# A change to a kernel

A Trainium2 kernel in raw Bass. Each change is traced through the code before it is run; then its result is given, and at the end why.

## The inputs

From the reference program:

~~~python
kernel_name = 'mk_adaln_attn_ffn_d2_seqx_r4_dc7b98'
~~~

The reference program's inputs, by name, type and shape:

~~~text
x: float32 [2, 1024, 256]
condB_tauraws: float32 [2]
cond_256: float32 [2, 64]
condB_bn2: float32 [2]
cond_1024: float32 [2, 256]
itok_B_0_2: int32 [2]
condB_zX: float32 [2]
condB_zY: float32 [2]
condB_zR: float32 [2]
itok_B_0_7: int32 [2]
L0_cond_tau_ctx: float32 []
L0_cond_Wg: float32 [256, 512]
L0_cond_bg: float32 [256]
L0_cond_Wn1: float32 [64, 256]
L0_cond_bn1: float32 [64]
L0_cond_Wsoma: float32 [256, 256]
L0_cond_bsoma: float32 [256]
L0_cond_Wtemp: float32 [256, 256]
L0_cond_btemp: float32 [256]
L0_cond_Wout: float32 [256, 256]
L0_cond_gamma: float32 [256]
L0_cond_beta: float32 [256]
L0_attn_ln1_w: float32 [256]
L0_attn_ln1_b: float32 [256]
L0_attn_in_proj_w: float32 [1160, 256]
L0_attn_conv_w: float32 [640, 4]
L0_attn_conv_b: float32 [640]
L0_attn_dt_bias: float32 [8]
L0_attn_A_log: float32 [8]
L0_attn_D: float32 [8]
L0_attn_norm_w: float32 [512]
L0_attn_out_proj_w: float32 [256, 512]
L0_attn_ln2_w: float32 [256]
L0_attn_ln2_b: float32 [256]
L0_attn_mlp_w1: float32 [1024, 256]
L0_attn_mlp_b1: float32 [1024]
L0_attn_mlp_w2: float32 [256, 1024]
L0_attn_mlp_b2: float32 [256]
L0_cond2_W1: float32 [256, 64]
L0_cond2_b1: float32 [64]
L0_cond2_v: float32 [64]
L0_ffn_keys: float32 [16, 256]
L0_ffn_w1: float32 [16, 1024, 256]
L0_ffn_b1: float32 [16, 1024]
L0_ffn_w2: float32 [16, 256, 1024]
L0_ffn_b2: float32 [16, 256]
L0_ffn_rw: float32 [16, 256]
L0_ffn_rb: float32 [16]
L1_attn_Wq: float32 [256, 256]
L1_attn_Wk: float32 [256, 256]
L1_attn_Wv: float32 [256, 256]
L1_attn_Wo: float32 [256, 256]
L1_attn_lambda_q1: float32 [32]
L1_attn_lambda_k1: float32 [32]
L1_attn_lambda_q2: float32 [32]
L1_attn_lambda_k2: float32 [32]
L1_attn_gamma: float32 [64]
L1_cond2_weight: float32 [8, 256, 256]
L1_cond2_bias: float32 [8, 256]
L1_ffn_wg: float32 [256, 8]
L1_ffn_w1: float32 [8, 256, 1024]
L1_ffn_b1: float32 [8, 1024]
L1_ffn_w2: float32 [8, 1024, 256]
L1_ffn_b2: float32 [8, 256]
~~~

## The kernel

This version passes the check below. Parts that the changes do not touch are left out, as marked.

~~~python
from contextlib import ExitStack
import numpy as np
import concourse.bass as bass
from concourse import mybir
F32 = mybir.dt.float32
I32 = mybir.dt.int32
U32 = mybir.dt.uint32
BF16 = mybir.dt.bfloat16
F32R = mybir.dt.float32r
ALU = mybir.AluOpType
ACT = mybir.ActivationFunctionType
AX = mybir.AxisListType
STAGE = "y"
B, T, E = 2, 1024, 256
N = B * T
P = 128
NT = N // P
TB = T // P
# ... lines 19 to 21 left out
HID = 64
DI, NH, DS, HD = 512, 8, 64, 64
CB = 5
FF = 1024
FB = FF // P
# ... lines 27 to 32 left out
COLS = [("bg", 2), ("bn1", 1), ("bsoma", 2), ("btemp", 2), ("blend", 4), ("wn2", 2), ("ln1w", 2), ("ln1b", 2),
        ("convw", 20), ("convb", 5), ("normw", 4), ("ln2w", 2), ("ln2b", 2), ("mlpb1", 8), ("c2b1", 1), ("c2v", 1),
# ... lines 35 to 77 left out
def cond_phase(nc, k):
    ps, c = k.ps, k.col
    with ExitStack() as ctx:
        def sb(name, shape, dt=F32):
            return ctx.enter_context(nc.sbuf_tensor(name, shape, dt))
# ... lines 83 to 101 left out
        def _(sp):
# ... lines 103 to 115 left out
            sp.dma_start(k.wop[:, :, :], k.d["wop"]).then_inc(k.s_wB, 16)
# ... lines 117 to 172 left out
        def _(act):
# ... lines 174 to 178 left out
            def evac(g, out, func, bias, m=P):
                act.wait_ge(k.c_mm, g + 1)
                nc.scalar.activation(out, ps[0:m, g % 8, :], func, bias=bias).then_inc(k.c_evac, 1)
# ... lines 182 to 195 left out
            for r in range(2):
                act.wait_ge(k.c_var, r + 1)
                nc.scalar.activation(rstd[:, :], mv[:, :, 1], ACT.Sqrt, bias=k.eps[:, 0:1]).then_inc(k.c_sd, 1)
        @block.vector
        def _(dve):
            then = chain(k, dve, "dve")
            nc.vector.memset(k.eps[:, :], EPS).then_inc(k.c_init, 1)
# ... lines 203 to 218 left out
            for b in range(B):
                tok = slice(b * T, (b + 1) * T)
                for f in range(EB):
                    nc.vector.tensor_tensor_scan(ctxT[:, f, tok], alpha[:, 2:3].to_broadcast([P, T]), xT[:, f, tok],
# ... lines 223 to 228 left out
            for b in range(B):
# ... lines 230 to 234 left out
                for f in (1, 0):
                    for d in range(2):
                        then(nc.vector.scalar_tensor_tensor(modT[:, d, f, tok], modT[:, d, 0, tok], 0.5,
                                                            gatT[:, f, tok], ALU.add, ALU.mult))
                        then(nc.vector.tensor_tensor_scan(modT[:, d, f, tok], alpha[:, d:d + 1].to_broadcast([P, T]),
# ... lines 240 to 275 left out
        def _(pool):
            pool.wait_ge(k.s_rows, 16)
            for q in range(4):
                r = k.res0[:, 4 * q:4 * q + 4, :]
                pool.wait_ge(k.c_norm, 4 * (q + 1))
                nc.gpsimd.tensor_tensor(r, r, k.row("gamma", 0, E).unsqueeze(1).to_broadcast([P, 4, E]),
                                        ALU.mult).then_inc(k.c_aff, 1)
                pool.wait_ge(k.c_aff, 2 * q + 1)
                nc.gpsimd.tensor_tensor(r, r, k.row("beta", 0, E).unsqueeze(1).to_broadcast([P, 4, E]),
# ... lines 285 to 292 left out
def transpose_phase(nc, k, src, dst, wname, bname, s):
    with nc.Block() as block:
# ... lines 295 to 302 left out
        def evacuate(eng, which):
            for g in range(which, NW * EB, 2):
# ... lines 305 to 309 left out
                elif bname is None:
                    if which:
                        nc.vector.tensor_scalar(out, k.ps[:, g, :], k.col(wname, f), None, ALU.mult)
                    else:
                        nc.scalar.activation(out, k.ps[:, g, :], ACT.Copy, scale=k.col(wname, f))
                elif which:
                    nc.vector.tensor_scalar(out, k.ps[:, g, :], k.col(wname, f), k.col(bname, f), ALU.mult, ALU.add)
                else:
                    nc.scalar.activation(out, k.ps[:, g, :], ACT.Identity, bias=k.col(bname, f),
                                         scale=k.col(wname, f))
# ... lines 320 to 325 left out
def inproj_phase(nc, k):
    ps = k.ps
    with ExitStack() as ctx:
        def sb(name, shape, dt=F32):
            return ctx.enter_context(nc.sbuf_tensor(name, shape, dt))
# ... lines 331 to 335 left out
        def _(pe):
            for i in range(NT):
                for j in range(EB):
                    last = nc.tensor.matmul(ps[:, DT, i * NH:(i + 1) * NH], k.hT[:, j, i * P:(i + 1) * P],
                                            k.win[:, j, 2 * DI + 2 * DS:], start=(i == 0 and j == 0),
                                            stop=(j == EB - 1), skip_group_check=True)
            last.then_inc(k.i_dt, 1)
            for g in range(CB * NW):
# ... lines 344 to 346 left out
                for j in range(EB):
                    last = nc.tensor.matmul(ps[:, g % 7, :], k.win[:, j, DI + cb * P:DI + (cb + 1) * P],
# ... lines 349 to 354 left out
                             skip_group_check=True).then_inc(k.i_cs, 1)
        @block.scalar
        def _(act):
            then = chain(k, act, "act")
            nc.scalar.activation(k.expA[:, :], k.row("alog", 0, NH), ACT.Exp).then_inc(k.i_expA, 1)
            act.wait_ge(k.i_abs, 1)
            then(nc.scalar.activation(z[:, 1, :], z[:, 1, :], ACT.Exp))
            nc.scalar.activation(z[:, 2, :], z[:, 1, :], ACT.Ln, bias=1.0).then_inc(k.i_ln, 1)
            for g in range(CB * NW):
                cb, w = g // NW, g % NW
                act.wait_ge(k.i_mm, g + 1)
                if cb >= 2 and w == 0:
                    act.wait_ge(k.i_conv, cb - 1)
                if g == 0:
                    act.wait_ge(k.i_pad, 1)
                at = 3 + (w % 2) * W
                nc.scalar.copy(pre[:, cb % 2, w // 2, at:at + W], ps[:, g % 7, :]).then_inc(k.i_evac, 1)
                if w == NW - 1 and cb >= 1:
                    act.wait_ge(k.i_conv, cb)
                    nc.scalar.activation(k.post[:, cb - 1, :], k.post[:, cb - 1, :], ACT.Silu).then_inc(k.i_silu, 1)
            act.wait_ge(k.i_conv, CB)
            nc.scalar.activation(k.post[:, CB - 1, :], k.post[:, CB - 1, :], ACT.Silu).then_inc(k.i_silu, 1)
            act.wait_ge(k.i_cs, 1)
            nc.scalar.activation(k.ecs[:, :], ps[:, DT, 0:P], ACT.Exp)
            nc.scalar.activation(k.etot[:, :], ps[0:DS, DT, P:2 * P], ACT.Exp)
        @block.vector
        def _(dve):
            then = chain(k, dve, "dve")
            nc.vector.memset(pre[:, :, :, 0:3], 0.0).then_inc(k.i_pad, 1)
            dve.wait_ge(k.i_dt, 1)
            heads = "p (i h) -> p i h"
            then(nc.vector.tensor_tensor(z[:, 0, :].rearrange(heads, h=NH), ps[:, DT, 0:P].rearrange(heads, h=NH),
                                         k.row("dtb", 0, NH).unsqueeze(1).to_broadcast([P, NT, NH]), ALU.add))
            then(nc.vector.tensor_scalar(z[:, 1, :], z[:, 0, :], -1.0, None, ALU.mult))
            nc.vector.tensor_tensor(z[:, 1, :], z[:, 0, :], z[:, 1, :], ALU.min).then_inc(k.i_abs, 1)
            dve.wait_ge(k.i_ln, 1)
            then(nc.vector.tensor_scalar(z[:, 3, :], z[:, 1, :], 1.0, -1.0, ALU.add, ALU.add))
            then(nc.vector.tensor_scalar(k.dt[:, :], z[:, 3, :], 0.0, None, ALU.is_equal))
            then(nc.vector.tensor_tensor(z[:, 3, :], z[:, 3, :], k.dt[:, :], ALU.add))
            then(nc.vector.tensor_tensor(z[:, 2, :], z[:, 2, :], k.dt[:, :], ALU.add))
            then(nc.vector.reciprocal(z[:, 3, :], z[:, 3, :]))
            then(nc.vector.tensor_tensor(z[:, 2, :], z[:, 2, :], z[:, 3, :], ALU.mult))
            then(nc.vector.tensor_tensor(z[:, 2, :], z[:, 2, :], z[:, 1, :], ALU.mult))
            then(nc.vector.scalar_tensor_tensor(k.dt[:, :], z[:, 0, :], 0.0, z[:, 2, :], ALU.max,
                                                ALU.add))
            nc.vector.tensor_scalar(z[:, 0, :], k.dt[:, :], -1.0, None, ALU.mult).then_inc(k.i_sp, 1)
            dve.wait_ge(k.i_sp, 1)
            dve.wait_ge(k.i_expA, 1)
            nc.vector.tensor_tensor(k.dtA[:, :].rearrange(heads, h=NH), z[:, 0, :].rearrange(heads, h=NH),
                                    k.expA[:, :].unsqueeze(1).to_broadcast([P, NT, NH]), ALU.mult).then_inc(k.i_dtA, 1)
            for cb in range(CB):
                dve.wait_ge(k.i_evac, NW * (cb + 1))
                out = k.post[:, cb, :].rearrange("p (b t) -> p b t", b=B)
                then(nc.vector.tensor_scalar(out, pre[:, cb % 2, :, 3:], k.col("convw", 4 * cb + 3),
                                             k.col("convb", cb), ALU.mult, ALU.add))
                for q in (2, 1, 0):
                    last = nc.vector.scalar_tensor_tensor(out, pre[:, cb % 2, :, q:q + T],
                                                          k.col("convw", 4 * cb + q), out, ALU.mult, ALU.add)
                    if q:
                        then(last)
                last.then_inc(k.i_conv, 1)
        @block.sync
        def _(sp):
            sp.wait_ge(k.i_silu, CB)
            sp.dma_start(k.CT[:, :], k.post[DS:2 * DS, CB - 1, :]).then_inc(k.s_ct, 16)
            sp.wait_ge(k.s_ct, 16)
def ssd_phase(nc, k):
    ps = k.ps
    Z, XT, BC, SEG, YD, YO, S = 0, 1, 2, 3, 5, 6, 7
# ... lines 424 to 429 stand in the diff
        xdt = sb("xdt", [P, 2, DI])
        xdd = sb("xdd", [P, 2, DI])
        Bt = sb("Bt", [P, 2, DS])
        cbm = sb("cbm", [P, P])
        G = sb("G", [P, NH, P])
        Ex = sb("Ex", [P, NH, P])
        M = sb("M", [P, 2, NH, P])
        y = sb("y", [P, 2, DI])
        h = sb("h", [DS, DI])
        hd = sb("hd", [DS, DI])
        sq = sb("sq", [P, DI])
        ss = sb("ss", [P, NT])
        yo = sb("yo", [P, DI])
        def heads(ap):
            return ap.rearrange("p (h w) -> p h w", h=NH)
        def per_head(t, i, p=P, w=HD):
            return t[0:p, i * NH:(i + 1) * NH].unsqueeze(2).to_broadcast([p, NH, w])
        def off(i):
            return i - i // TB
        block = ctx.enter_context(nc.Block())
        @block.tensor
        def _(pe):
            def prepare(i):
                tok = slice(i * P, (i + 1) * P)
                if i:
                    pe.wait_ge(k.m_xst, i)
                for f in range(4):
                    last = nc.tensor.transpose(ps[:, XT, f * P:(f + 1) * P], k.post[:, f, tok], k.const("ident"))
                last.then_inc(k.m_xt, 1)
                if i:
                    pe.wait_ge(k.m_bcu, 2 * i)
                nc.tensor.transpose(ps[:, BC, 0:DS], k.post[0:DS, 4, tok], k.const("ident", 0, DS)[0:DS, :])
                nc.tensor.matmul(ps[:, BC, P:2 * P], k.post[0:DS, 4, tok], k.CT[:, tok], start=True,
                                 stop=True).then_inc(k.m_bc, 1)
                pe.wait_ge(k.m_G, i + 1)
                if i:
                    pe.wait_ge(k.m_E, i)
                for q in range(NH):
                    last = nc.tensor.matmul(ps[:, SEG + q // 4, (q % 4) * P:(q % 4 + 1) * P], G[:, q, :],
                                            k.const("le"), start=(q % 4 == 0), stop=True, skip_group_check=True)
                last.then_inc(k.m_seg, 1)
                if i:
                    pe.wait_ge(k.m_sz, i)
                for j in range(EB):
                    last = nc.tensor.matmul(ps[:, Z, :], k.hT[:, j, tok], k.win[:, j, 0:DI], start=(j == 0),
                                            stop=(j == EB - 1))
                last.then_inc(k.m_z, 1)
            def combine(i):
                c = i % TB
                pe.wait_ge(k.m_M, i + 1)
                pe.wait_ge(k.m_xdt, i + 1)
                if i:
                    pe.wait_ge(k.m_y2, i)
                for q in range(NH):
                    last = nc.tensor.matmul(ps[:, YD, q * HD:(q + 1) * HD], M[:, i % 2, q, :],
                                            xdt[:, i % 2, q * HD:(q + 1) * HD], start=(q == 0), stop=True,
                                            skip_group_check=True)
                last.then_inc(k.m_yd, 1)
                if c:
                    pe.wait_ge(k.m_h, i - i // TB)
                    if off(i) > 1:
                        pe.wait_ge(k.m_y1, off(i) - 1)
                    nc.tensor.matmul(ps[:, YO, :], k.CT[:, i * P:(i + 1) * P], h[:, :], start=True,
                                     stop=True).then_inc(k.m_yo, 1)
                if c < TB - 1:
                    pe.wait_ge(k.m_xdd, i + 1)
                    if i:
                        pe.wait_ge(k.m_h, i - i // TB)
                    nc.tensor.matmul(ps[0:DS, S, :], Bt[:, i % 2, :], xdd[:, i % 2, :], start=True,
                                     stop=True).then_inc(k.m_S, 1)
            prepare(0)
            for i in range(NT):
                if i + 1 < NT:
                    prepare(i + 1)
                combine(i)
        @block.scalar
        def _(act):
            def square(i):
                act.wait_ge(k.m_yg, i + 1)
                nc.scalar.activation(sq[:, :], k.yg(i), ACT.Square, accum_out=ss[:, i:i + 1]).then_inc(k.m_ss, 1)
                act.wait_ge(k.m_ss, i + 1)
            for i in range(NT):
                act.wait_ge(k.m_xt, i + 1)
                if i >= 2:
                    act.wait_ge(k.m_xD, i - 1)
                    act.wait_ge(k.m_xdt, i - 1)
                nc.scalar.copy(xst[:, i % 2, :], ps[:, XT, :]).then_inc(k.m_xst, 1)
                act.wait_ge(k.m_seg, i + 1)
                if i:
                    act.wait_ge(k.m_M, i)
                    act.wait_ge(k.m_xdd, i)
# ... lines 521 to 534 stand in the diff
                if i:
                    pool.wait_ge(k.m_seg, i)
                nc.gpsimd.tensor_tensor(G[:, :, :], k.const("gt").unsqueeze(1).to_broadcast([P, NH, P]),
                                        per_head(k.dtA, i, w=P), ALU.mult).then_inc(k.m_G, 1)
                pool.wait_ge(k.m_xst, i + 1)
                if i >= 2:
                    pool.wait_ge(k.m_xdd, i - 1)
                    pool.wait_ge(k.m_yd, i - 1)
                nc.gpsimd.tensor_tensor(heads(xdt[:, i % 2, :]), heads(xst[:, i % 2, :]), per_head(k.dt, i),
                                        ALU.mult).then_inc(k.m_xdt, 1)
                if i >= 2:
                    pool.wait_ge(k.m_y2, i - 1)
# ... lines 547 to 552 stand in the diff
            def prepare(i):
                dve.wait_ge(k.m_bc, i + 1)
                if i >= 2:
                    dve.wait_ge(k.m_S, i - 1 - (i - 1) // TB)
                nc.vector.tensor_copy(Bt[:, i % 2, :], ps[:, BC, 0:DS]).then_inc(k.m_bcu, 1)
                if i:
                    dve.wait_ge(k.m_M, i)
                nc.vector.tensor_tensor(cbm[:, :], ps[:, BC, P:2 * P], k.const("le"), ALU.mult).then_inc(k.m_bcu, 1)
                dve.wait_ge(k.m_bcu, 2 * i + 2)
                dve.wait_ge(k.m_E, i + 1)
                if i >= 2:
# ... lines 564 to 572 stand in the diff
                dve.wait_ge(k.m_xD, i + 1)
                nc.vector.tensor_tensor(yi, ps[:, YD, :], xD[:, i % 2, :], ALU.add).then_inc(k.m_y2, 1)
                dve.wait_ge(k.m_y2, i + 1)
                if c:
                    dve.wait_ge(k.m_yo, off(i))
                    nc.vector.tensor_tensor(heads(yo[:, :]), heads(ps[:, YO, :]), per_head(k.ecs, i),
                                            ALU.mult).then_inc(k.m_y1, 1)
                    dve.wait_ge(k.m_y1, off(i))
                    then(nc.vector.tensor_tensor(yi, yi, yo[:, :], ALU.add))
                if c == 0:
                    dve.wait_ge(k.m_S, i - i // TB + 1)
                    nc.vector.tensor_copy(h[:, :], ps[0:DS, S, :]).then_inc(k.m_h, 1)
                elif c < TB - 1:
                    then(nc.vector.tensor_tensor(heads(hd[:, :]), heads(h[:, :]), per_head(k.etot, i, p=DS),
                                                 ALU.mult))
                    dve.wait_ge(k.m_S, i - i // TB + 1)
                    nc.vector.tensor_tensor(h[:, :], hd[:, :], ps[0:DS, S, :], ALU.add).then_inc(k.m_h, 1)
# ... lines 590 to 596 stand in the diff
                    prepare(i + 1)
                combine(i)
def outproj_phase(nc, k):
    ps = k.ps
    with ExitStack() as ctx:
        def sb(name, shape, dt=F32):
            return ctx.enter_context(nc.sbuf_tensor(name, shape, dt))
        ygT = sb("ygT", [P, 3, 4, P])
        stats = sb("stats2", [P, NT, 6])
        mv = sb("mv2", [P, NT, 2])
        rstd = sb("rstd2", [P, NT])
        TR, OUT = 0, 4
        block = ctx.enter_context(nc.Block())
        @block.sync
        def _(sp):
            sp.dma_start(k.mw1[:, :, :], k.d["mw1"]).then_inc(k.s_mw, 16)
            sp.dma_start(k.mw2[:, :, :], k.d["mw2"]).then_inc(k.s_mw, 16)
        @block.tensor
        def _(pe):
            def turn(i):
                if i >= 4:
                    pe.wait_ge(k.o_evac, i - 3)
                for f in range(4):
                    last = nc.tensor.transpose(ps[:, TR + i % 4, f * P:(f + 1) * P], k.yg(i)[:, f * P:(f + 1) * P],
                                               k.const("ident"))
                last.then_inc(k.o_tr, 1)
            turn(0)
            turn(1)
            for i in range(NT):
                if i + 2 < NT:
                    turn(i + 2)
                pe.wait_ge(k.o_evac, i + 1)
                if i >= 4:
                    pe.wait_ge(k.o_x, i - 3)
                for f in range(4):
                    last = nc.tensor.matmul(ps[:, OUT + i % 4, 0:E], ygT[:, i % 3, f, :], k.wop[:, f, :],
                                            start=(f == 0), stop=(f == 3))
                last.then_inc(k.o_mm, 1)
        @block.scalar
        def _(act):
            for i in range(NT):
                act.wait_ge(k.o_tr, i + 1)
                if i >= 3:
                    act.wait_ge(k.o_mm, i - 2)
                nc.scalar.copy(ygT[:, i % 3, :, :], ps[:, TR + i % 4, :].rearrange("p (f t) -> p f t", f=4)
                               ).then_inc(k.o_evac, 1)
            act.wait_ge(k.o_var, 1)
            nc.scalar.activation(rstd[:, :], mv[:, :, 1], ACT.Sqrt, bias=k.eps[:, 0:1]).then_inc(k.o_sd, 1)
        @block.vector
        def _(dve):
            then = chain(k, dve, "dve")
            then(nc.vector.reciprocal(k.rms[:, :], k.rms[:, :]))
            for i in range(NT):
                dve.wait_ge(k.o_mm, i + 1)
                nc.vector.scalar_tensor_tensor(k.res0[:, i, :], ps[:, OUT + i % 4, 0:E], k.rms[:, i:i + 1],
                                               k.res0[:, i, :], ALU.mult, ALU.add).then_inc(k.o_x, 1)
                dve.wait_ge(k.o_x, i + 1)
                then(nc.vector.bn_stats(stats[:, i, :], k.res0[:, i, :]))
                last = nc.vector.bn_aggr(mv[:, i, :], stats[:, i, :])
            last.then_inc(k.o_var, 1)
            dve.wait_ge(k.o_sd, 1)
            then(nc.vector.reciprocal(rstd[:, :], rstd[:, :]))
            for i in range(NT):
                nc.vector.tensor_scalar(k.hn[:, i, :], k.res0[:, i, :], mv[:, i, 0:1], rstd[:, i:i + 1],
                                        ALU.subtract, ALU.mult)
        @block.gpsimd
        def _(pool):
            for q in range(4):
                pool.wait_ge(k.o_x, 4 * (q + 1))
# ... lines 666 to 668 left out
                nc.gpsimd.tensor_tensor(xs, xs, k.row("mlpb2", 0, E).unsqueeze(1).to_broadcast([P, 4, E]), ALU.add)
def mlp_phase(nc, k):
    ps = k.ps
    with ExitStack() as ctx:
# ... lines 673 to 702 left out
        def _(act):
            for w in range(NW):
                for f in range(FB):
# ... lines 706 to 708 left out
                    nc.scalar.activation(hid[:, w % 2, f, :], ps[:, (w * FB + f) % 4, :], ACT.Gelu,
                                         bias=k.col("mlpb1", f)).then_inc(k.p_act, 1)
# ... lines 711 to 716 left out
def pool_phase(nc, k):
    ps = k.ps
    A, ROW, MISC, UU = 0, 2, 4, 5
    PO = (6, 7, 0, 1)
    with ExitStack() as ctx:
        def sb(name, shape, dt=F32):
            return ctx.enter_context(nc.sbuf_tensor(name, shape, dt))
# ... lines 724 to 731 left out
        D = sb("D", [P, B, TB, P])
# ... lines 733 to 736 left out
        mx = sb("mx", [P, TB])
        mxd = sb("mxd", [8, TB])
        mxc = sb("mxc", [8, B])
        e8 = sb("e8", [P, B, TB, 8])
        ex = sb("ex", [P, B, TB])
        wt = sb("wt", [8, B, TB, P])
# ... lines 743 to 751 left out
        def _(pe):
# ... lines 753 to 766 left out
            for i in range(NT):
                last = nc.tensor.matmul(ps[:, MISC, i:i + 1], aT[:, i * P:(i + 1) * P], k.col("c2v", 0)[0:HID],
                                        start=(i == 0), stop=True, skip_group_check=True)
            last.then_inc(k.q_col, 1)
            for b in range(B):
# ... lines 772 to 774 left out
                for c in range(TB):
                    last = nc.tensor.matmul(ps[0:8, UU, 0:E + 1], e8[:, b, c, :], k.X[:, b * TB + c, :],
                                            start=(c == 0), stop=(c == TB - 1))
                last.then_inc(k.q_sum, 1)
            for b in range(B):
                pe.wait_ge(k.q_U, b + 1)
                pe.wait_ge(k.q_D, b + 1)
                for c in range(TB):
                    i = b * TB + c
# ... lines 784 to 789 left out
        def _(act):
            then = chain(k, act, "act")
            for w in range(NW):
                act.wait_ge(k.q_a, w + 1)
                nc.scalar.activation(aT[:, w * W:(w + 1) * W], ps[0:HID, A + w % 2, :], ACT.Tanh,
                                     bias=k.col("c2b1", 0)[0:HID]).then_inc(k.q_tanh, 1)
# ... lines 796 to 798 left out
            for b in range(B):
                act.wait_ge(k.q_ex, b + 1)
                nc.scalar.activation(ex[:, b, :], ex[:, b, :], ACT.Exp).then_inc(k.q_exp, 1)
                act.wait_ge(k.q_dex, b + 1)
                for c in range(TB):
                    last = nc.scalar.activation(D[:, b, c, :], D[:, b, c, :], ACT.Exp,
                                                bias=scol[:, b * TB + c:b * TB + c + 1])
                nc.scalar.activation(wt[:, b, :, :], wt[:, b, :, :], ACT.Exp, bias=mxc[:, b:b + 1]).then_inc(k.q_D, 1)
        @block.vector
        def _(dve):
            then = chain(k, dve, "dve")
            nc.vector.tensor_scalar(vb[:, :], k.const("ones")[0:HID], k.col("c2v", 0)[0:HID], None,
# ... lines 811 to 827 left out
            for b in range(B):
                dve.wait_ge(k.q_srow, 2 * (b + 1))
                s = srow[:, b * T:(b + 1) * T]
                then(nc.vector.tensor_reduce(mx[:, :], s.rearrange("p (c t) -> p c t", c=TB), AX.X, ALU.max))
                nc.vector.tensor_tensor(ex[:, b, :], scol[:, b * TB:(b + 1) * TB], mx[:, :],
# ... lines 833 to 836 left out
                nc.vector.tensor_tensor(e8[:, b, :, :], k.const("delta8", 0, 64).rearrange("p (c q) -> p c q", c=8),
                                        ex[:, b, :].unsqueeze(2).to_broadcast([P, TB, 8]), ALU.mult).then_inc(k.q_e8, 1)
# ... lines 839 to 846 left out
                rows = negm[:, :].rearrange("p (c t) -> p c t", c=TB)
                then(nc.vector.tensor_tensor(D[:, b, :, :], rows, pen[:, :].unsqueeze(1).to_broadcast([P, TB, P]),
                                             ALU.add))
                nc.vector.tensor_tensor(wt[:, b, :, :], rows[0:8], pbl[:, :].unsqueeze(2).to_broadcast([8, TB, P]),
                                        ALU.add).then_inc(k.q_dex, 1)
                cb = cnt[:, b * TB:(b + 1) * TB]
                then(nc.vector.tensor_scalar(srev[:, 0:TB], k.const("cntp", 0, TB), -1.0, T + 1.0, ALU.mult, ALU.add))
                then(nc.vector.tensor_scalar(srev[:, TB:2 * TB], k.const("cntp", 0, TB), 0.0, T - 1.0, ALU.mult,
                                             ALU.add))
                blend(cb, (k.const("cntp", 0, TB), srev[:, 0:TB], srev[:, TB:2 * TB]), b)
# ... lines 857 to 867 left out
def route_phase(nc, k):
    ps = k.ps
    KK, LG, TR, CNT, BO = 0, 1, 2, 6, 7
    with ExitStack() as ctx:
        def sb(name, shape, dt=F32):
            return ctx.enter_context(nc.sbuf_tensor(name, shape, dt))
# ... lines 874 to 933 left out
        def _(dve):
# ... lines 935 to 941 left out
            then(nc.vector.tensor_tensor(lg[:, :, :], ps[:, LG, 0:NT * E0].rearrange("p (i e) -> p i e", e=E0),
                                         rb[:, :].unsqueeze(1).to_broadcast([P, NT, E0]), ALU.add))
# ... lines 944 to 948 left out
            nc.vector.tensor_tensor(w4[:, :, :], v8[:, :, 0:TOPK], v8[:, :, 0:1].to_broadcast([P, NT, TOPK]),
# ... lines 950 to 955 left out
            then(nc.vector.tensor_tensor(w4[:, :, :], w4[:, :, :], den[:, :].unsqueeze(2).to_broadcast([P, NT, TOPK]),
                                         ALU.mult))
            then(nc.vector.memset(wd[:, :, :], 0.0))
            for q in range(TOPK):
                wide = lambda ap: ap.to_broadcast([P, NT, E0])
                then(nc.vector.tensor_tensor(oh[:, :, :], k.const("iota", 0, E0).unsqueeze(1).to_broadcast([P, NT, E0]),
# ... lines 962 to 980 left out
            then(nc.vector.tensor_tensor(pm, nj[:, 2:3, :].to_broadcast([1, E0, E0]),
                                         iota.unsqueeze(2).to_broadcast([1, E0, E0]), ALU.is_equal))
            pick = big[:, 0:E0 * E0].rearrange("p (s e) -> p s e", e=E0)
            def permute(out, values):
                then(nc.vector.tensor_tensor(pick, pm, values.to_broadcast([1, E0, E0]), ALU.mult))
# ... lines 986 to 994 left out
            then(nc.vector.tensor_tensor(a[:, :, :], a[:, :, :], iota[:, 0:NB].unsqueeze(1).to_broadcast([1, E0, NB]),
                                         ALU.mult))
            for e in range(E0):
                then(nc.vector.tensor_tensor(eq[:, e], rk[:, e:e + 1, :].to_broadcast([1, NB, NB]),
                                             iota[:, 0:NB].unsqueeze(2).to_broadcast([1, NB, NB]), ALU.is_equal))
                then(nc.vector.tensor_tensor(eq[:, e], eq[:, e], a[:, e:e + 1, :].to_broadcast([1, NB, NB]), ALU.mult))
# ... lines 1001 to 1026 left out
def experts_phase(nc, k):
    ps = k.ps
    with ExitStack() as ctx:
        def sb(name, shape, dt=F32):
            return ctx.enter_context(nc.sbuf_tensor(name, shape, dt))
# ... lines 1032 to 1116 left out
        def _(act):
# ... lines 1118 to 1123 left out
            def job(n, q, blk, p, sel):
                act.wait_ge(k.e_split, p * 6 + (3 * q + 9))
                for f in range(FB):
# ... lines 1127 to 1129 left out
                    nc.scalar.activation(hid[:, f, :], ps[:, f // 2, (f % 2) * JOB:(f % 2 + 1) * JOB], ACT.Gelu,
                                         bias=b1[q][:, f:f + 1]).then_inc(k.e_act, 1)
# ... lines 1132 to 1165 left out
def laplace_phase(nc, k):
    ps = k.ps
    with ExitStack() as ctx:
        def sb(name, shape, dt=F32):
            return ctx.enter_context(nc.sbuf_tensor(name, shape, dt))
# ... lines 1171 to 1210 left out
        def _(act):
            for w in range(NW):
                for f in range(EB):
# ... lines 1214 to 1216 left out
                    for s in range(4):
                        r = slice(32 * s, 32 * s + 32)
                        last = nc.scalar.activation(k.qT[r, 4 * f + s, w * W:(w + 1) * W],
                                                    ps[r, (Q + EB * w + f) % 8, :], ACT.Copy, scale=32.0 ** -0.5)
# ... lines 1221 to 1255 left out
HEADS = 4
UNITS = NT * HEADS
def attention_phase(nc, k):
    ps = k.ps
    TR, PV = 4, 6
    with ExitStack() as ctx:
        def sb(name, shape, dt=F32):
            return ctx.enter_context(nc.sbuf_tensor(name, shape, dt))
# ... lines 1264 to 1274 left out
        def unit(n):
            i, h = n // HEADS, n % HEADS
            return i, i % TB, h
# ... lines 1278 to 1280 left out
        at, first = 0, []
        for n in range(UNITS):
            first.append(at)
            at += len(groups(n))
        first.append(at)
# ... lines 1286 to 1290 left out
        def _(pe):
# ... lines 1292 to 1306 left out
            def turn(n):
                pe.wait_ge(k.a_d, n + 1)
                for g, blks in enumerate(groups(n)):
                    if first[n] + g >= 2:
                        pe.wait_ge(k.a_ev, first[n] + g - 1)
                    for j in blks:
                        last = nc.tensor.transpose(ps[:, TR + (first[n] + g) % 2, (j % 4) * P:(j % 4 + 1) * P],
                                                   pr[:, n % 3, 0, j * P:(j + 1) * P], k.const("ident"))
                    last.then_inc(k.a_tr, 1)
            def product(n):
# ... lines 1317 to 1319 left out
                for g, blks in enumerate(groups(n)):
                    pe.wait_ge(k.a_ev, first[n] + g + 1)
# ... lines 1322 to 1337 left out
        def _(act):
            act.wait_ge(k.a_lam, 1)
            nc.scalar.activation(lam[:, 64:66], lam[:, 64:66], ACT.Exp).then_inc(k.a_lexp, 1)
            def turn(n):
                for g, blks in enumerate(groups(n)):
                    act.wait_ge(k.a_tr, first[n] + g + 1)
                    if n >= 2 and g == 0:
                        act.wait_ge(k.a_pv, n - 1)
                    nc.scalar.copy(dT[:, n % 2, blks[0]:blks[-1] + 1, :],
                                   ps[:, TR + (first[n] + g) % 2, 0:len(blks) * P].rearrange("p (j t) -> p j t", t=P)
                                   ).then_inc(k.a_ev, 1)
            def exponentials(n, u):
                wide = (unit(n)[1] + 1) * P
                act.wait_ge(k.a_max, 2 * n + u + 1)
                if n >= 3 and u == 0:
                    act.wait_ge(k.a_tr, first[n - 2])
                nc.scalar.activation(pr[:, n % 3, u, 0:wide], half(n, u, wide), ACT.Exp, bias=nmax[:, n % 2, u:u + 1],
# ... lines 1355 to 1363 left out
        def _(dve):
# ... lines 1365 to 1390 left out
            def collect(i):
                dve.wait_ge(k.a_pv, HEADS * (i + 1))
                then(nc.vector.reciprocal(rc[:, :], sums[:, 0, HEADS * i:HEADS * (i + 1)]))
                heads = k.att[:, i, :].rearrange("p (h d) -> p h d", h=HEADS)
                nc.vector.tensor_tensor(heads, ps[:, PV + i % 2, 0:E].rearrange("p (h d) -> p h d", h=HEADS),
                                        rc[:, :].unsqueeze(2).to_broadcast([P, HEADS, 64]),
# ... lines 1397 to 1411 left out
def attention_norm_phase(nc, k):
    with nc.Block() as block:
        @block.scalar
        def _(act):
            nc.scalar.activation(k.ms[:, :, :], k.ms[:, :, :], ACT.Sqrt, bias=k.eps[:, 0:1],
                                 scale=1.0 / 64).then_inc(k.n_sd, 1)
        @block.vector
        def _(dve):
# ... lines 1420 to 1423 left out
            heads = k.att[:, :, :].rearrange("p i (h d) -> p (i h) d", h=HEADS)
            scale = k.ms[:, :, :].rearrange("p i h -> p (i h)").unsqueeze(2).to_broadcast([P, NT * HEADS, 64])
            half = NT * HEADS // 2
            nc.vector.tensor_tensor(heads[:, 0:half], heads[:, 0:half], scale[:, 0:half], ALU.mult).then_inc(k.n_1, 1)
        @block.gpsimd
        def _(pool):
            pool.wait_ge(k.n_1, 1)
            heads = k.att[:, :, :].rearrange("p i (h d) -> p (i h) d", h=HEADS)
            scale = k.ms[:, :, :].rearrange("p i h -> p (i h)").unsqueeze(2).to_broadcast([P, NT * HEADS, 64])
            half = NT * HEADS // 2
            nc.gpsimd.tensor_tensor(heads[:, half:], heads[:, half:], scale[:, half:], ALU.mult)
# ... lines 1435 to 1454 left out
def subject_phase(nc, k):
    ps = k.ps
    with ExitStack() as ctx:
        def sb(name, shape, dt=F32):
            return ctx.enter_context(nc.sbuf_tensor(name, shape, dt))
# ... lines 1460 to 1478 left out
        def _(sp):
# ... lines 1480 to 1487 left out
            sp.dma_start(k.xs.rearrange("(p q) e -> p q e", p=P),
                         zero[:, :].unsqueeze(1).to_broadcast([P, ST, E])).then_inc(k.s_xz, 16)
# ... lines 1490 to 1521 left out
        def _(act):
            for w in range(NW):
                for f in range(EB):
                    act.wait_ge(k.u_mm, EB * w + f + 1)
                    nc.scalar.activation(cT[:, f, w * W:(w + 1) * W], ps[:, EB * w + f, :], ACT.Identity,
                                         bias=bs[:, w // 2, f:f + 1]).then_inc(k.u_c, 1)
# ... lines 1528 to 1534 left out
        def _(dve):
# ... lines 1536 to 1546 left out
            nc.vector.tensor_tensor(lg[:, :, :], lg[:, :, :], v8[:, :, 0:1].to_broadcast(wide),
                                    ALU.subtract).then_inc(k.u_sub, 1)
            then(nc.vector.tensor_copy(ix[:, :], i8[:, :, 0]))
            nc.vector.tensor_tensor(oh[:, :, :], k.const("iota", 0, E1).unsqueeze(1).to_broadcast(wide),
                                    ix[:, :].unsqueeze(2).to_broadcast(wide), ALU.is_equal).then_inc(k.u_oh, 1)
# ... lines 1552 to 1572 left out
    ps = k.ps
# ... lines 1574 to 1621 left out
def capacity_phase(nc, k):
    ps = k.ps
    chunks = [(0, P), (P, P), (2 * P, CAP - 2 * P)]
    NC = len(chunks)
    with ExitStack() as ctx:
# ... lines 1627 to 1675 left out
        def _(act):
            for e in range(E1):
                for f in range(FB):
# ... lines 1679 to 1681 left out
                    nc.scalar.activation(hid[:, e % 2, f, :], ps[:, (e * FB + f) % 4, 0:CAP], ACT.Relu,
                                         bias=k.col("b1b", e * FB + f)).then_inc(k.f_act, 1)
# ... lines 1684 to 1702 left out
        @block.vector
        def _(dve):
            for i in range(NT):
                dve.wait_ge(k.s_take[i], 16)
                nc.vector.scalar_tensor_tensor(g[:, i, :], g[:, i, :], k.gate[:, i:i + 1], k.X[:, i, 0:E], ALU.mult,
                                               ALU.add).then_inc(k.g_x, 1)
        @block.sync
        def _(sp):
            out = k.d["out"].rearrange("(i p) e -> p i e", p=P)
            for q in range(4):
                sp.wait_ge(k.g_x, 4 * (q + 1))
                sp.dma_start(out[:, 4 * q:4 * q + 4, :], g[:, 4 * q:4 * q + 4, :]).then_inc(k.s_out, 16)
            sp.wait_ge(k.s_out, 64)
def dump_phase(nc, k, src):
    with nc.Block() as block:
        @block.sync
        def _(sp):
            sp.dma_start(k.d["out"].rearrange("(i p) e -> p i e", p=P), src).then_inc(k.s_out, 16)
            sp.wait_ge(k.s_out, 16)
def taken(nc):
    def take(names):
        handles = [nc.alloc_semaphore(name) for name in names.split()]
        take.handles += handles
        return handles
    take.handles = []
    return take
def network(nc, d):
    class Shared:
        pass
    k = Shared()
    k.d = d
    with ExitStack() as ctx:
        def sb(name, shape, dt=F32):
            return ctx.enter_context(nc.sbuf_tensor(name, shape, dt))
        k.cols = sb("cols", [P, NCOL])
        k.rows = sb("rows", [P, NROW])
        k.consts = sb("consts", [P, NCONST])
        k.win = sb("win", [P, EB, 1160])
        k.wop = sb("wop", [P, 4, E])
        k.c2w = sb("c2w", [P, EB, HID])
        k.keysT, k.rwT = (sb(n, [P, EB, E0]) for n in ("keysT", "rwT"))
        k.b2a = sb("b2a", [E0, E])
        k.eps = sb("eps", [P, 1])
        k.X = sb("X", [P, NT, E + 1])
        k.ps = ctx.enter_context(nc.psum_tensor("ps", [P, 8, W], F32))
        def piece(tensor, table, name, at, n):
            return tensor[:, table[name][0] + at:table[name][0] + at + n]
        k.col = lambda name, at, n=1: piece(k.cols, COL_AT, name, at, n)
        k.row = lambda name, at, n=1: piece(k.rows, ROW_AT, name, at, n)
        k.const = lambda name, at=0, n=P: piece(k.consts, CONST_AT, name, at, n)
        k.s_out, k.s_it1, k.s_wC = taken(nc)("s_out s_it1 s_wC")
        k.chains = {n: (ctx.enter_context(nc.semaphore(f"own_{n}")), [0]) for n in ("dve", "act", "pool")}
        first = taken(nc)
        k.s_small, k.s_rows, k.s_wA, k.s_wB, k.s_x, k.s_xT_0, k.s_xT_1 = first("s_small s_rows s_wA s_wB s_x s_xT_0 s_xT_1")
        k.s_xT_2, k.s_xT_3, k.c_mm, k.c_evac, k.c_ctx, k.c_w2b, k.c_blend = first("s_xT_2 s_xT_3 c_mm c_evac c_ctx c_w2b c_blend")
        k.c_sg, k.c_out, k.c_tau, k.c_bdiff, k.c_bexp, k.c_var, k.c_sd = first("c_sg c_out c_tau c_bdiff c_bexp c_var c_sd")
        k.c_dve, k.c_init, k.c_norm, k.c_aff, k.c_hn = first("c_dve c_init c_norm c_aff c_hn")
        k.i_dt, k.i_evac, k.i_mm, k.i_dtA, k.i_sp, k.i_cs, k.i_expA = first("i_dt i_evac i_mm i_dtA i_sp i_cs i_expA")
        k.i_abs, k.i_ln, k.i_conv, k.i_pad, k.i_silu, k.s_ct, k.s_mw = first("i_abs i_ln i_conv i_pad i_silu s_ct s_mw")
        k.m_xst, k.m_xt, k.m_bcu, k.m_bc, k.m_G, k.m_E, k.m_seg = first("m_xst m_xt m_bcu m_bc m_G m_E m_seg")
        k.m_sz, k.m_z, k.m_M, k.m_xdt, k.m_y2, k.m_yd, k.m_h = first("m_sz m_z m_M m_xdt m_y2 m_yd m_h")
        k.m_y1, k.m_yo, k.m_xdd, k.m_S, k.m_yg, k.m_ss, k.m_xD = first("m_y1 m_yo m_xdd m_S m_yg m_ss m_xD")
        k.o_evac, k.o_tr, k.o_x, k.o_mm, k.o_var, k.o_sd, k.o_add = first("o_evac o_tr o_x o_mm o_var o_sd o_add")
        k.p_act, k.p_up, k.p_x, k.p_down = first("p_act p_up p_x p_down")
        k.r_k2, k.r_kk, k.r_G, k.r_lg, k.r_wd, k.r_cnt, k.r_tr = first("r_k2 r_kk r_G r_lg r_wd r_cnt r_tr")
        k.r_wT, k.r_b2, k.r_bo, k.r_v, k.r_exp, k.r_sel, k.e_y = first("r_wT r_b2 r_bo r_v r_exp r_sel e_y")
        k.e_act, k.e_up, k.e_down, k.s_e_0, k.s_e_1, k.r_hi = first("e_act e_up e_down s_e_0 s_e_1 r_hi")
        k.e_split, k.e_h1, k.e_h2, k.e_lo, k.e_dhi = first("e_split e_h1 e_h2 e_lo e_dhi")
# ... lines 1771 to 1777 stand in the diff
            def arena(name, shape, dt=F32):
                return layer0.enter_context(nc.sbuf_tensor(name, shape, dt))
            k.hT = arena("hT", [P, EB, N])
            stream = layer0.enter_context(ExitStack())
            k.res0, k.hn = (stream.enter_context(nc.sbuf_tensor(n, [P, NT, E], F32)) for n in ("res0", "hn"))
            cond_phase(nc, k)
            if STAGE == "res0":
                return dump_phase(nc, k, k.res0[:, :, :])
            with ExitStack() as mamba:
                def inner(name, shape, dt=F32):
                    return mamba.enter_context(nc.sbuf_tensor(name, shape, dt))
                k.post = inner("post", [P, CB, N])
                k.CT = inner("CT", [DS, N])
                k.rms = inner("rms", [P, NT])
                k.dt, k.dtA, k.ecs = (inner(n, [P, P]) for n in ("dt", "dtA", "ecs"))
                k.etot = inner("etot", [DS, P])
                k.expA = inner("expA", [P, NH])
                transpose_phase(nc, k, k.hn, k.hT, "ln1w", "ln1b", {"mm": k.t_1})
                inproj_phase(nc, k)
                ygB = inner("ygB", [P, NT // 2, DI])
                ygA = k.hn[:, :, :].rearrange("p i e -> p (i e)").rearrange("p (i e) -> p i e", e=DI)
                k.yg = lambda i: ygA[:, i, :] if i < NT // 2 else ygB[:, i - NT // 2, :]
                ssd_phase(nc, k)
                k.mw1 = k.post[:, 0, :].rearrange("p (j n) -> p j n", j=EB)
                k.mw2 = k.post[:, 1, :].rearrange("p (j n) -> p j n", j=FB)
                outproj_phase(nc, k)
                if STAGE == "x1m":
                    return dump_phase(nc, k, k.res0[:, :, :])
                transpose_phase(nc, k, k.hn, k.hT, "ln2w", "ln2b", {"mm": k.t_2})
                mlp_phase(nc, k)
            if STAGE == "x1":
                return dump_phase(nc, k, k.X[:, :, 0:E])
            transpose_phase(nc, k, k.X, k.hT, None, None, {"mm": k.t_3})
            stream.close()
            k.hTh, k.hTl = (arena(n, [P, EB, N], F32R) for n in ("hTh", "hTl"))
            pooled = layer0.enter_context(ExitStack())
            k.pooled = pooled.enter_context(nc.sbuf_tensor("pooled", [P, NT, E], F32))
            pool_phase(nc, k)
            if STAGE == "pooled":
                return dump_phase(nc, k, k.pooled[:, :, :])
            transpose_phase(nc, k, k.pooled, k.hT, None, None, {"mm": k.t_4})
            pooled.close()
            k.wE = arena("wE", [P, E0, NT])
            k.wT = k.win[:, :, :].rearrange("p j n -> p (j n)")[0:E0, 0:N]
            k.w1s = [arena(f"ew1s_{q}", [P, EB, FF]) for q in range(2)]
            k.w2s = [arena(f"ew2s_{q}", [P, FB, E]) for q in range(2)]
            k.b1s = [arena(f"eb1s_{q}", [P, FB]) for q in range(2)]
            k.jobs = arena("jobs", [1, JT["blk"] + E0 * NB], I32)
            route_phase(nc, k)
            experts_phase(nc, k)
            if STAGE == "x2":
                return dump_phase(nc, k, k.X[:, :, 0:E])
        nc.clear_and_free_semaphores(first.handles)
        nc.all_engine_barrier()
        second = taken(nc)
        k.t_5, k.t_6, k.t_7, k.l_mm, k.l_qk, k.l_vm, k.l_du = second("t_5 t_6 t_7 l_mm l_qk l_vm l_du")
        k.l_q, k.l_k, k.l_v, k.l_nb, k.l_zero = second("l_q l_k l_v l_nb l_zero")
        k.a_exp, k.a_qk, k.a_d, k.a_ev, k.a_tr, k.a_att, k.a_pv = second("a_exp a_qk a_d a_ev a_tr a_att a_pv")
        k.a_mask, k.a_lam, k.a_lexp, k.a_max, k.n_sd, k.n_1, k.n_mm = second("a_mask a_lam a_lexp a_max n_sd n_1 n_mm")
        [k.n_x] = second("n_x")
        k.s_wgt, k.s_xz, k.s_put, k.s_b2b, k.u_zero, k.u_mm, k.u_c = second("s_wgt s_xz s_put s_b2b u_zero u_mm u_c")
        k.u_lg, k.u_row, k.u_tr, k.u_oh, k.u_cum, k.u_sub, k.u_exp = second("u_lg u_row u_tr u_oh u_cum u_sub u_exp")
        k.v_tr, k.f_y, k.f_act, k.f_up, k.f_down, k.g_x = second("v_tr f_y f_act f_up f_down g_x")
        k.s_ws, k.v_ev, k.s_f, k.s_g, k.s_ys = ([nc.alloc_semaphore(f"{n}{q}") for q in range(2)]
                                                for n in ("s_ws", "v_ev", "s_f", "s_g", "s_ys"))
        k.s_xr = [nc.alloc_semaphore(f"s_xr{q}") for q in range(5)]
        k.s_take = [nc.alloc_semaphore(f"s_take{q}") for q in range(NT)]
        with ExitStack() as layer1:
# ... lines 1846 to 1879 left out
def layout(v):
# ... lines 1881 to 1883 left out
    for n, w in (("wsoma", "L0_cond_Wsoma"), ("wtemp", "L0_cond_Wtemp"), ("wout", "L0_cond_Wout"),
                 ("wn1", "L0_cond_Wn1"), ("wg", "L0_cond_Wg"), ("win", "L0_attn_in_proj_w"),
                 ("wop", "L0_attn_out_proj_w"), ("mw1", "L0_attn_mlp_w1"), ("mw2", "L0_attn_mlp_w2"),
# ... lines 1887 to 1907 left out
    cols = {"bg": v["L0_cond_bg"], "bn1": v["L0_cond_bn1"], "bsoma": v["L0_cond_bsoma"], "btemp": v["L0_cond_btemp"],
            "ln1w": v["L0_attn_ln1_w"], "ln1b": v["L0_attn_ln1_b"], "convb": v["L0_attn_conv_b"],
            "normw": v["L0_attn_norm_w"], "ln2w": v["L0_attn_ln2_w"], "ln2b": v["L0_attn_ln2_b"],
# ... lines 1911 to 1941 left out
~~~

## The check

Each version is built for the chip and then run in the instruction-level simulator with its race detector on. The run must end, and the outputs must be finite and agree with the reference within bounds. A version can fail by a data race, a semaphore race, a deadlock, NaN or inf, wrong values, a read of memory that it has not written, or a refusal by the build. The simulator fills memory that was never written with NaN and refuses most reads of bytes that still belong to an earlier tile.

## Change 1, to the kernel above

~~~diff
--- before.py
+++ after.py
@@ -424,6 +424,7 @@
     with ExitStack() as ctx:
         def sb(name, shape, dt=F32):
             return ctx.enter_context(nc.sbuf_tensor(name, shape, dt))
+        tz = sb("tz", [P, DI])
         sz = sb("sz", [P, 2, DI])
         xst = sb("xst", [P, 2, DI])
         xD = sb("xD", [P, 2, DI])
@@ -521,14 +522,14 @@
                 nc.scalar.activation(Ex[:, :, :], ps[:, SEG:SEG + 2, :].rearrange("p b (q t) -> p (b q) t", q=4),
                                      ACT.Exp).then_inc(k.m_E, 1)
                 act.wait_ge(k.m_z, i + 1)
-                if i >= 2:
-                    act.wait_ge(k.m_yg, i - 1)
-                nc.scalar.activation(sz[:, i % 2, :], ps[:, Z, :], ACT.Silu).then_inc(k.m_sz, 1)
+                if i:
+                    act.wait_ge(k.m_sz, i)
+                nc.scalar.activation(tz[:, :], ps[:, Z, :], ACT.Tanh, scale=0.5).then_inc(k.m_tz, 1)
                 if i >= 2:
                     square(i - 2)
             square(NT - 2)
             square(NT - 1)
-            nc.scalar.activation(k.rms[:, :], ss[:, :], ACT.Sqrt, bias=k.eps[:, 0:1], scale=1.0 / DI)
+            nc.scalar.activation(k.rms[:, :], ss[:, :], ACT.Sqrt, bias=k.eps[:, 0:1], scale=0.25 / DI)
         @block.gpsimd
         def _(pool):
             for i in range(NT):
@@ -547,6 +548,12 @@
                 nc.gpsimd.tensor_tensor(heads(xD[:, i % 2, :]), heads(xst[:, i % 2, :]),
                                         k.row("dskip", 0, NH).unsqueeze(2).to_broadcast([P, NH, HD]),
                                         ALU.mult).then_inc(k.m_xD, 1)
+                pool.wait_ge(k.m_xdt, i + 1)
+                pool.wait_ge(k.m_E, i + 1)
+                if i >= 2:
+                    pool.wait_ge(k.m_S, i - 1 - (i - 1) // TB)
+                nc.gpsimd.tensor_tensor(heads(xdd[:, i % 2, :]), heads(xdt[:, i % 2, :]),
+                                        Ex[:, :, P - 1:P].to_broadcast([P, NH, HD]), ALU.mult).then_inc(k.m_xdd, 1)
         @block.vector
         def _(dve):
             then = chain(k, dve, "dve")
@@ -564,9 +571,11 @@
                     dve.wait_ge(k.m_yd, i - 1)
                 nc.vector.tensor_tensor(M[:, i % 2, :, :], Ex[:, :, :],
                                         cbm[:, :].unsqueeze(1).to_broadcast([P, NH, P]), ALU.mult).then_inc(k.m_M, 1)
-                dve.wait_ge(k.m_xdt, i + 1)
-                nc.vector.tensor_tensor(heads(xdd[:, i % 2, :]), heads(xdt[:, i % 2, :]),
-                                        Ex[:, :, P - 1:P].to_broadcast([P, NH, HD]), ALU.mult).then_inc(k.m_xdd, 1)
+                if i >= 2:
+                    dve.wait_ge(k.m_yg, i - 1)
+                dve.wait_ge(k.m_tz, i + 1)
+                nc.vector.scalar_tensor_tensor(sz[:, i % 2, :], tz[:, :], 1.0, ps[:, Z, :], ALU.add,
+                                               ALU.mult).then_inc(k.m_sz, 1)
             def combine(i):
                 c, yi = i % TB, y[:, i % 2, :]
                 dve.wait_ge(k.m_yd, i + 1)
@@ -590,7 +599,7 @@
                 dve.wait_ge(k.m_sz, i + 1)
                 nc.vector.tensor_tensor(k.yg(i), yi, sz[:, i % 2, :], ALU.mult).then_inc(k.m_yg, 1)
             for f in range(4):
-                nc.vector.tensor_scalar(k.wop[:, f, :], k.wop[:, f, :], k.col("normw", f), None, ALU.mult)
+                nc.vector.tensor_scalar(k.wop[:, f, :], k.wop[:, f, :], k.col("normw", f), 0.5, ALU.mult, ALU.mult)
             prepare(0)
             for i in range(NT):
                 if i + 1 < NT:
@@ -1771,7 +1780,7 @@
         k.t_1, k.t_2, k.t_3, k.t_4, k.s_it = first("t_1 t_2 t_3 t_4 s_it")
         k.q_tanh, k.q_a, k.q_vb, k.q_srow, k.q_row, k.q_col, k.q_e8 = first("q_tanh q_a q_vb q_srow q_row q_col q_e8")
         k.q_U, k.q_sum, k.q_D, k.q_out, k.q_pool, k.q_ex, k.q_exp = first("q_U q_sum q_D q_out q_pool q_ex q_exp")
-        [k.q_dex] = first("q_dex")
+        k.q_dex, k.m_tz = first("q_dex m_tz")
         k.s_xT = [k.s_xT_0, k.s_xT_1, k.s_xT_2, k.s_xT_3]
         k.s_e = [k.s_e_0, k.s_e_1]
         with ExitStack() as layer0:
~~~

### Trace

1. Hunks in order.
- SBUF buffer `tz` [128, 512] F32, 2048 bytes per partition.
- ScalarE: Silu into `sz` becomes `Tanh` with `scale=0.5` into `tz`; wait on `m_yg` becomes a wait on `m_sz`; increment becomes `m_tz`. The final Sqrt takes `0.25 / DI`.
- GpSimd gains the `xdd` product with waits on `m_xdt`, `m_E`, `m_S`, and increments `m_xdd`.
- VectorE loses that product and its `m_xdt` wait; it gains waits on `m_yg`, `m_tz` and a `scalar_tensor_tensor` from `tz` and PSUM bank Z into `sz`, incrementing `m_sz`.
- `wop` scaling gains a factor 0.5.
- `m_tz` is allocated.

2. Arithmetic. silu(z) = z·sigmoid(z) = 0.5·z·(1 + tanh(z/2)). The new `sz` is `(tz + 1.0) * Z`, that is 2·silu(z). So `k.yg(i)` is doubled and the sum of squares in `ss` is four times larger. Does the normalisation absorb it exactly, epsilon included? Sqrt(ss·0.25/DI + eps) equals the old value, so `k.rms` is unchanged. The out-projection then multiplies doubled `yg` by `wop` scaled by 0.5, and the two factors cancel. `wop` is read as a matmul operand only in `outproj_phase` among printed lines, and `yg` is read by `square` and `turn` there. The values agree; for very negative z the cancellation in 1 + tanh leaves an absolute error near 1e-7·|z|, which is small.

3. Operand legality. `scalar_tensor_tensor(sz, tz, 1.0, ps[:, Z, :], ...)` has one SBUF and one PSUM input on VectorE; the Trainium skill's PSUM page allows at most one tensor input from PSUM, so it stands. The GpSimd product uses `xdd`, `xdt` and `Ex`, all SBUF; GpSimd has no PSUM operand. The broadcast of `Ex[:, :, P - 1:P]` to [128, 8, 64] fits `heads(xdt)`, [128, 8, 64]. `tensor_scalar` with a pointer scalar and an immediate 0.5 is the form already used with two scalars.

4. `tz` lifetime. Trip 0: ACT waits `m_z` 1, writes `tz`, `m_tz` = 1; DVE waits `m_tz` 1, reads `tz`, `m_sz` = 1. Trip 1: ACT waits `m_sz` 1 before overwriting. Trip 7: ACT waits `m_sz` 7, meaning the reads of trips 0 to 6 are complete. Trip 15: waits 15. A single slot is therefore safe through `act.wait_ge(k.m_sz, i)`.

5. Bank Z. PE writes Z(i) after `pe.wait_ge(k.m_sz, i)`. Now that increment comes from the DVE read of Z(i-1), which itself follows `m_tz` i, which follows the ACT read. Both readers are complete before PE overwrites. ACT and DVE read the bank one after the other: DVE(i) waits `m_tz` i+1, and ACT(i+1) waits `m_sz` i+1. DVE has no wait on `m_z`, but ACT waited on it before the tanh, so the order is transitive. No bank collision is left.

6. `sz` slots. Slot i%2 was last read by the `yg(i-2)` product on DVE. `dve.wait_ge(k.m_yg, i - 1)` is met by that product's completion: trip 2 waits 1, trip 15 waits 14. The DVE order is prepare(i), after combine(i-2), so this wait is on something already issued. `yg(i)` waits `m_sz` i+1, a completion of its own engine's write. The new direct wait on `m_yg` also covers the `y` slot's reuse in combine(i).

7. `xdd` slots on GpSimd, wait `m_S >= i - 1 - (i - 1)//8`. S is produced for every i except 7 and 15.
- i=2: wait 1, S(0) has read slot 0.
- i=8: 7 - 0 = 7, S(6) is the seventh, slot 0 is free.
- i=9: 8 - 1 = 7; xdd(7) in slot 1 was read by no matmul, and S(5) is covered.
- i=10: 9 - 1 = 8, S(8) is the eighth.
- i=15: 14 - 1 = 13; S(13) is number 7 + 6 = 13.

Is the write-after-write xdd(7) to xdd(9) ordered? xdd(9) waits `m_E` 10, and ACT's exp of trip 9 waited `m_xdd` 9, so xdd(7) is complete.

8. Sources of the moved product. `pool.wait_ge(k.m_xdt, i + 1)` waits for GpSimd's own write, as the skill's GPSIMD page asks of reads across cores. `Ex` is read after `m_E` i+1, and ACT overwrites `Ex` only after `m_M` i and `m_xdd` i. Next, xdt(i) in slot i%2 waits `m_xdd` i-1, so xdd(i-2) has finished reading. PE reads `xdd` after `m_xdd` i+1. Each of `m_xdd`, `m_sz` and `m_tz` has a single incrementing engine, so a count cannot be met by a different increment.

9. Deadlock, the main suspicion: GpSimd used to run G(i+1) without waiting for exp(i). Trip 0: PE prepare(0) needs G(0), `m_G` = 1, finishes seg(0) and Z(0). ACT writes xst(0), Ex(0); GpSimd finishes xdt, xD, xdd(0). DVE writes M(0), then waits `m_tz` 1, which ACT gives from Z(0); `m_sz` = 1. PE prepare(1) needs G(1) (after xdd(0), `m_E` 1), `m_bcu` 2, `m_sz` 1: all met. Then ACT trip 1 needs `m_M` 1, `m_xdd` 1, seg(1), `m_z` 2, `m_sz` 1; DVE prepare(1) gets `m_tz` 2 and then combine(0) runs, with PE combine(0) issued after prepare(1).

10. Middle trip, i=5. GpSimd: G(5) waits `m_seg` 5; xD(5) waits `m_y2` 4 from DVE combine(3); xdd(5) waits `m_E` 6 and `m_S` 4 from PE combine(3). PE order is prepare(4), combine(3), prepare(5), combine(4), so combine(3) needs only M(3), xdt(3), xdd(3) and h from combine(2). ACT trip 5 waits `m_M` 5, `m_xdd` 5 (GpSimd trip 4), `m_z` 6, `m_sz` 5 (DVE prepare(4)), then square(3) waits `m_yg` 4 from DVE combine(3), which DVE issues before prepare(5). DVE prepare(5) waits `m_tz` 6, issued by ACT before square(3). Everything points to earlier work.

11. Last trip. PE prepare(15) and combine(14), combine(15). xdd(15) waits `m_E` 16 and `m_S` 13; neither depends on PE combine(15). ACT square(14) and square(15) wait `m_yg` 15, 16, which DVE gives. No cycle.

12. Removed waits. DVE's `m_xdt` wait protected only its read of `xdt`, now gone. ACT's `m_yg` wait protected `sz`, which ACT no longer writes; `square` keeps its own `m_yg` wait. `m_tz` sits in `first`, cleared with the others, and the count of semaphores printed is about 118.

13. Space. Printed buffers live in this phase, with `tz`, come to about 200480 bytes of about 212,800 per partition. The widths of `cols`, `rows`, `consts`, `keysT` and `rwT` are left out, so the total cannot be formed; the growth is 2 KiB. This stays a residual risk.

14. Forecast: no ordering or value fault is found. The riskiest new access is DVE's read of bank Z against PE's next write, closed by `pe.wait_ge(k.m_sz, i)` with `m_sz` now incremented by that read. The residue is the unprinted space total. A pass is expected.

Verdict before the run: it passes the check (chance of passing: 88 in 100).

### Result

The version passed the check.

## Why change 1 passed

A near version deadlocked:

~~~text
DeadlockException: Deadlock detected!
simulate(): machine quiescent with 13 timeline(s) still parked — deadlock:
  Core 0: PE waits for DVE, DVE waits for PE.
  The program has branches, so an instruction said to be still to come may never run.
  Core 0: PE is stuck at I-1024 (Matmult, kernel.py:475): m_sz (Sem153) is 0 and must be >= 1. DVE I-2006 (TensorScalarPtr, kernel.py:587) would add 1, but comes 3 instructions after I-2002, where DVE is stuck; 15 more instructions would add to it.
[cut]
~~~

From that version to this one:

~~~diff
--- before.py
+++ after.py
@@ -572,4 +572,9 @@
                 nc.vector.tensor_tensor(M[:, i % 2, :, :], Ex[:, :, :],
                                         cbm[:, :].unsqueeze(1).to_broadcast([P, NH, P]), ALU.mult).then_inc(k.m_M, 1)
+                if i >= 2:
+                    dve.wait_ge(k.m_yg, i - 1)
+                dve.wait_ge(k.m_tz, i + 1)
+                nc.vector.scalar_tensor_tensor(sz[:, i % 2, :], tz[:, :], 1.0, ps[:, Z, :], ALU.add,
+                                               ALU.mult).then_inc(k.m_sz, 1)
             def combine(i):
                 c, yi = i % TB, y[:, i % 2, :]
@@ -584,7 +589,4 @@
                     dve.wait_ge(k.m_y1, off(i))
                     then(nc.vector.tensor_tensor(yi, yi, yo[:, :], ALU.add))
-                dve.wait_ge(k.m_tz, i + 1)
-                nc.vector.scalar_tensor_tensor(sz[:, i % 2, :], tz[:, :], 1.0, ps[:, Z, :], ALU.add,
-                                               ALU.mult).then_inc(k.m_sz, 1)
                 if c == 0:
                     dve.wait_ge(k.m_S, i - i // TB + 1)
~~~

The riskiest point is where DVE produces `sz`. PE's `prepare(i)` holds its Z matmuls on `pe.wait_ge(k.m_sz, i)`, and PE runs `prepare(i + 1)` before `combine(i)`. So `m_sz` must rise without anything from PE's `combine(i)`. In the passing version it does: `prepare(0)` on DVE waits for `m_tz` 1, which needs nothing from PE beyond its `prepare(0)`, then issues the `scalar_tensor_tensor` that adds to `m_sz`. PE's `prepare(1)` is released, and `combine(0)` follows.

The near version kept that instruction inside DVE's `combine(i)`, behind `dve.wait_ge(k.m_yd, i + 1)`. `m_yd` 1 comes from PE's `combine(0)`, queued after the Z matmuls of `prepare(1)`, which wait for `m_sz` 1. The message shows this: PE is stuck at a Matmult with `m_sz` 0, and the DVE TensorScalarPtr that would add 1 comes 3 instructions after I-2002, where DVE is stuck. The message is cut before naming DVE's wait; in `combine(0)`, `m_yd` is the only wait on PE ahead of that instruction.

Moving the `m_tz` wait and the `scalar_tensor_tensor` breaks the cycle; the diff also adds `dve.wait_ge(k.m_yg, i - 1)`, which keeps `sz[:, i % 2, :]` from being overwritten before `yg(i-2)` has read it. The deciding rule comes from the code: an in-order queue cannot wait on what another engine issues only after a wait on an increment that stands behind that first wait in the same queue.

On a chip. No chip run of this version is shown, and a pass in the simulator leaves that open.

The trace in hindsight. The forecast was right. Step 9 decided it: it took `m_sz` 1 from DVE's `prepare(0)` and placed PE's `combine(0)` after `prepare(1)`. Step 10 is false in "combine(3) needs only M(3), xdt(3), xdd(3) and h": PE's `combine(3)` also waits `m_y2` 3 and, since `off(3)` is 3, `m_y1` 2. Both come from DVE's `combine(2)`, issued earlier, so the conclusion stands. Step 12's "about 118" counts only `first`; the three of `s_out s_it1 s_wC` and three chain semaphores make 124 printed as held here. Step 13 rested on left-out widths; the build settles that doubt, since the version fits.

To carry over. When a computation that frees a PSUM bank moves to another engine, check that its place in that queue precedes any wait on work the bank's writer issues after its own wait for the release. In this kernel, with the writer running one trip ahead, the prepare stage is such a place.
